# A change to a kernel

A Trainium2 kernel in raw Bass. Each change is traced through the code before it is run; then its result is given, and at the end why.

## The inputs

From the reference program:

~~~python
kernel_name = 'mk_adaln_ffn_d2_seqx_r4_0c89f5'
~~~

The reference program's inputs, by name, type and shape:

~~~text
x: float32 [4, 512, 512]
fside_BxSxS_0: float32 [4, 512, 512]
cond_512: float32 [4, 128]
L0_cond_w: float32 [512]
L0_cond_u: float32 [512]
L0_ffn_gate_w: float32 [8, 512]
L0_ffn_router_bias: float32 [8]
L0_ffn_W1: float32 [8, 512, 352]
L0_ffn_W3: float32 [8, 512, 352]
L0_ffn_W2: float32 [8, 352, 512]
L0_ffn_sw1: float32 [704, 512]
L0_ffn_sw3: float32 [704, 512]
L0_ffn_sw2: float32 [512, 704]
L1_cond_w: float32 [512]
L1_cond_u: float32 [512]
L1_ffn_gate_w: float32 [14, 512]
L1_ffn_cls_w: float32 [14, 512]
L1_ffn_extra_scale: float32 [14]
L1_ffn_extra_bias: float32 [14]
L1_ffn_wg: float32 [14, 352, 512]
L1_ffn_wu: float32 [14, 352, 512]
L1_ffn_wd: float32 [14, 512, 352]
L1_ffn_sg: float32 [704, 512]
L1_ffn_su: float32 [704, 512]
L1_ffn_sd: float32 [512, 704]
~~~

## The kernel

This version passes the check below. Parts that the changes do not touch are left out, as marked.

~~~python
from contextlib import ExitStack
import numpy as np
import concourse.bass as bass
from concourse import mybir
P = 128
B, T, D = 4, 512, 512
N = B * T
NT = N // P
C = D // P
F = 352
FC = -(-F // P)
EXPERTS = (8, 14)
K = 2
SLOTS = tuple(N * K // P + e for e in EXPERTS)
UP = C * 2 * F
WC = UP + FC * D
PIECES = ((0, UP // 2), (UP // 2, UP), (UP, WC))
NP, UPP = len(PIECES), 2
UP_PIECES, DOWN_PIECES = range(UPP), range(UPP, NP)
EM, SM = max(EXPERTS), max(SLOTS)
LAYERS = len(EXPERTS)
NW = LAYERS * B * C
AHEAD_X = 4
SLOT_UNITS = (NT * 2 + EXPERTS[0] - 4) // 4
SLOT_ROUNDS = SLOT_UNITS // 2
LATE = (3, 2, 2)
assert NW // 2 + SLOT_UNITS + sum(LATE) == NW and SLOT_UNITS % 2
E30 = float(np.float32(np.exp(np.float32(30.0))))
def build(nc, x, kt, cond, wdec, ub, gates, bias, scale1, wts, out):
    f32, i32, f32r = mybir.dt.float32, mybir.dt.int32, mybir.dt.float32r
    ALU, ACT, AX = mybir.AluOpType, mybir.ActivationFunctionType, mybir.AxisListType
    ds = bass.ds
    ctx = ExitStack()
    with ctx:
        def sb(name, shape, dt=f32):
            return ctx.enter_context(nc.sbuf_tensor(name, shape, dt))
        def ps(name):
            return ctx.enter_context(nc.psum_tensor(name, [P, 512], f32))
        def sem(name):
            return ctx.enter_context(nc.semaphore(name))
        base_d = nc.dram_tensor("base_d", [N + P, D], f32, kind="Internal").ap()
        x1_d = nc.dram_tensor("x1_d", [N + P, D], f32, kind="Internal").ap()
        acc_d = (x1_d, out)
        xacc = sb("xacc", [P, NT, D])
        ratio = sb("ratio", [P, B, C, T])
        raw = sb("raw", [P, WC])
        w_hi = sb("w_hi", [P, 2 * WC], f32r)
        w_lo = sb("w_lo", [P, 2 * WC], f32r)
        ident = sb("ident", [P, P])
        before = sb("before", [P, P])
        ones = sb("ones", [P, P])
        bTs = sb("bTs", [P, 4 * D])
        bT = [bTs[:, i * D:(i + 1) * D] for i in range(4)]
        xs = bT
        xTh = [sb(f"xTh{i}", [P, C * P], f32r) for i in range(2)]
        xTl = [sb(f"xTl{i}", [P, C * P], f32r) for i in range(2)]
        g = [sb(f"g{i}", [P, FC * P]) for i in range(2)]
        gTh = sb("gTh", [P, FC * P], f32r)
        gTl = sb("gTl", [P, FC * P], f32r)
        yb = [sb(f"yb{i}", [P, D]) for i in range(2)]
        btok = yb
        kb = [sb(f"kb{i}", [P, T]) for i in range(2)]
        ek = [sb(f"ek{i}", [P, T]) for i in range(2)]
        euk = [sb(f"euk{i}", [P, T]) for i in range(2)]
        ekv, eukv = sb("ekv", [P, T]), sb("eukv", [P, T])
        fwd = sb("fwd", [P, T])
        bwd = sb("bwd", [P, T + 1])
        rec = sb("rec", [P, T])
        condb = ekv[:, :].rearrange("p (b n) -> p b n", b=B)
        wl = sb("wl", [P, LAYERS, C])
        ul = sb("ul", [P, NW])
        dec = sb("dec", [P, LAYERS, B, C])
        osc = sb("osc", [P, LAYERS, B, C])
        tf = sb("tf", [P, B])
        dfac, sfac = sb("dfac", [P, B]), sb("sfac", [P, B])
        gw = [sb("gw0", [P, C, EXPERTS[0]]), sb("gw1", [P, C, 2 * EXPERTS[1]])]
        biasb = [sb(f"biasb{l}", [P, EXPERTS[l]]) for l in range(LAYERS)]
        scaleb = sb("scaleb", [P, EXPERTS[1]])
        iota_e = sb("iota_e", [P, EM])
        rows_j = sb("rows_j", [P, NT])
        iota_s = sb("iota_s", [P, SM])
        seg = sb("seg", [P, EM, NT])
        rA, rB, rC, rD = sb("rA", [P, D]), fwd, rec, bTs
        zrow = rA
        oh = [ekv, eukv]
        both = bwd
        m16 = [sb(f"m16{i}", [P, NT]) for i in range(3)]
        cnt = [sb(f"cnt{i}", [P, EM]) for i in range(4)]
        wsel2 = sb("wsel2", [P, K * NT])
        wsel = [wsel2[:, j * NT:(j + 1) * NT] for j in range(K)]
        pos2 = sb("pos2", [P, K * NT])
        pos_i = sb("pos_i", [P, K * NT], i32)
        row_q, slot_s = sb("row_q", [P, K * NT]), sb("slot_s", [P, K * NT])
        iota_q = sb("iota_q", [P, P])
        token1 = sb("token1", [P, K, NT])
        spare1 = sb("spare1", [P, 1])
        flat_ratio = ratio[:, :, :, :].rearrange("p b c t -> p (b c t)")
        in_row = flat_ratio[:, 0:K * NT * P].rearrange("p (k q) -> p k q", k=K * NT)
        def in_slot(l):
            n = SLOTS[l]
            return flat_ratio[:, K * NT * P:K * NT * (P + 2 * n)].rearrange("p (k a s) -> p k a s", k=K * NT, a=2)
        slot_w = sb("slot_w", [P, SM])
        slot_f = sb("slot_f", [P, 2, SM])
        slot_i = sb("slot_i", [P, SM], i32)
        CHANGED, ORD, UPCODE, DOWNCODE, OTHER, BUF = range(6)
        BUF1 = 1024
        tab = sb("tab", [P, 5, SM], i32)
        tabf = sb("tabf", [P, 6, SM])
        chosen = sb("chosen", [P, EM + 2], i32)
        h1 = [ps(f"h1_{i}") for i in range(2)]
        h3 = [ps(f"h3_{i}") for i in range(2)]
        XT, GT, Y, LG = ps("XT"), ps("GT"), ps("Y"), ps("LG")
        params_in = sem("params_in")
        wkv_p_in = sem("wkv_p_in")
        xacc_in = [sem(f"xacc_in{t}") for t in range(NT)]
        consts = sem("consts")
        spare_zero = sem("spare_zero")
        dw_in = [sem(f"dw_in{p}") for p in range(NP)]
        dw_hi, dw_lo = sem("dw_hi"), sem("dw_lo")
        ex_in = [[sem(f"ex_in{l}_{p}") for p in range(NP)] for l in range(LAYERS)]
        ex_hi = [sem(f"ex_hi{l}") for l in range(LAYERS)]
        ex_lo = [sem(f"ex_lo{l}") for l in range(LAYERS)]
        xs_in = [sem(f"xs_in{i}") for i in range(AHEAD_X)]
        y_out = sem("y_out")
        raw_landed = sem("raw_landed")
        acc_out = sem("acc_out")
        k_in = [sem(f"k_in{i}") for i in range(2)]
        base_out = [sem(f"base_out{i}") for i in range(2)]
        h1_ps, h3_ps = sem("h1_ps"), sem("h3_ps")
        silu_sb = sem("silu_sb")
        g_sb = sem("g_sb")
        gT_ps = sem("gT_ps")
# ... lines 133 to 151 left out
        U = [0, 2 * NT + SLOTS[0]]
        X = [0, 2 * NT + SLOTS[0]]
        V = [0, NT + SLOTS[0]]
        W = [0, 3 * NP]
        def static_buffer(m):
            return WC if m // NP % 3 == 1 else 0
        PARTS = {0: (("fin", 1),), 1: (("x", 0),), 2: (("fin", 2),), 3: (("x", 1),), 4: (("fin", 3),),
                 5: (("x", 2),), 7: (("fin", 4), ("x", 3))}
        LAST = {0: (("fin", 1), ("fin", 2), ("fin", 3))}
        AHEAD = 5
        def parts(b, k):
            table = LAST if b == B - 1 else PARTS
            before_k = sum(len(table.get(i, ())) for i in range(k))
            return [(kind, j, b * 8 + (AHEAD + before_k + n)) for n, (kind, j) in enumerate(table.get(k, ()))]
        block = ctx.enter_context(nc.Block())
        @block.sync
        def _(sp):
            def load_w(l, e, p, loaded):
                lo, hi = PIECES[p]
                sp.dma_start(raw[:, lo:hi], wts[l][ds(e, 1), :, lo:hi].rearrange("e p n -> (e p) n")).then_inc(loaded[p], 16)
            def load_x(l, t):
                sp.dma_start(xacc[:, t, :], (x, x1_d)[l][t * P:(t + 1) * P, :]).then_inc(xacc_in[t], 16)
            def store_base(l, t, q):
                sp.wait_ge(xT_sb, q + (2 * NT * l + 1))
                sp.dma_start(base_d[t * P:(t + 1) * P, :], btok[t % 2][:, :]).then_inc(base_out[t % 2], 16)
            def store_acc(l, t):
                sp.wait_ge(y_added, NT * l + t + 2)
                sp.dma_start(acc_d[l][t * P:(t + 1) * P, :], xacc[:, t, :]).then_inc(acc_out, 16)
            def load_ahead(l, s, pieces):
                changed = sp.value_load(tab[0:1, CHANGED, ds(s, 1)])
                with sp.If(changed > 0):
                    o = sp.value_load(tab[0:1, ORD, ds(s, 1)], min_val=0, max_val=EM - 1)
                    e = sp.value_load(chosen[0:1, ds(o + 2, 1)], min_val=0, max_val=EXPERTS[l] - 1)
                    for p in pieces:
                        sp.wait_ge(ex_lo[l], o * NP + (p + 2))
                        load_w(l, e, p, ex_in[l])
            for l in range(LAYERS):
                E, NS = EXPERTS[l], SLOTS[l]
                if l == 0:
                    sp.dma_start(condb, cond.rearrange("p (b n) -> p b n", b=B)).then_inc(wkv_p_in, 16)
                    sp.dma_start(wl[:, :, :], wdec.rearrange("p (l c) -> p l c", l=LAYERS)).then_inc(wkv_p_in, 16)
                    sp.dma_start(ul[:, :], ub).then_inc(wkv_p_in, 16)
                    for p in range(NP):
                        load_w(l, E, p, dw_in)
                    for t in range(4):
                        load_x(l, t)
                    for i in range(2):
                        sp.dma_start(gw[i][:, :, :], gates[i].rearrange("p (c e) -> p c e", c=C)).then_inc(params_in, 16)
                        sp.dma_start(biasb[i][:, :], bias[i]).then_inc(params_in, 16)
                    sp.dma_start(scaleb[:, :], scale1).then_inc(params_in, 16)
                else:
                    o = sp.value_load(tab[0:1, ORD, SLOTS[0] - 1:SLOTS[0]], min_val=0, max_val=EM - 1)
                    for p in range(NP):
                        sp.wait_ge(ex_in[0][p], o * 16 + 32)
                        load_w(l, E, p, dw_in)
                    sp.wait_ge(acc_out, 16 * NT)
                    sp.wait_ge(y_out, 16 * SLOTS[0])
                    for t in range(4):
                        load_x(l, t)
                for p in range(NP):
                    sp.wait_ge(dw_lo, W[l] + p + 1)
                    load_w(l, E + 1, p, dw_in)
                for t in range(4, NT):
                    load_x(l, t)
                if l == 0:
                    sp.wait_ge(consts, 1)
                    for d in (base_d, *acc_d):
                        sp.dma_start(d[N:N + P, :], zrow[:, :]).then_inc(spare_zero, 16)
                store_base(l, 0, 4)
                for b in range(B):
                    for k in range(8):
                        for kind, j, q in parts(b, k):
                            if kind == "fin":
                                store_base(l, b * 4 + j, q)
                        if k % 2:
                            store_acc(l, b * 4 + k // 2)
                        if b == B - 1 and k == 5:
                            sp.wait_ge(routed, l + 1)
                            first = sp.value_load(chosen[0:1, 0:1], min_val=0, max_val=E - 1)
                            for p in range(NP):
                                sp.wait_ge(dw_lo, W[l] + NP + p + 1)
                                load_w(l, first, p, dw_in)
                second = sp.value_load(chosen[0:1, 1:2], min_val=0, max_val=E - 1)
                for p in range(NP):
                    sp.wait_ge(dw_lo, W[l] + 2 * NP + p + 1)
                    load_w(l, second, p, ex_in[l])
                load_ahead(l, 0, UP_PIECES)
                with sp.Fori(0, NS - 1) as s:
                    load_ahead(l, s, DOWN_PIECES)
                    load_ahead(l, s + 1, UP_PIECES)
                load_ahead(l, NS - 1, DOWN_PIECES)
            sp.wait_ge(y_out, 16 * (SLOTS[0] + SLOTS[1]))
            sp.wait_ge(acc_out, 16 * NT * LAYERS)
            sp.wait_ge(spare_zero, 48)
        @block.gpsimd
        def _(pool):
            for n in range(2):
                pool.dma_start(kb[n][:, :], kt[n, :, :]).then_inc(k_in[n], 16)
            nc.gpsimd.memset(zrow[:, :], 0.0).then_inc(consts, 1)
            nc.gpsimd.memset(ones[:, :], 1.0).then_inc(consts, 1)
            nc.gpsimd.memset(ident[:, :], 0.0).then_inc(consts, 1)
            pool.wait_ge(consts, 3)
            nc.gpsimd.affine_select(out=ident[:, :], in_=ident[:, :], compare_op=ALU.not_equal, fill=1.0, base=0,
                                    pattern=[[-1, P]], channel_multiplier=1).then_inc(consts, 1)
            nc.gpsimd.affine_select(out=before[:, :], in_=ones[:, :], compare_op=ALU.is_gt, fill=0.0, base=0,
                                    pattern=[[1, P]], channel_multiplier=-1).then_inc(consts, 1)
            def iota(dst, pattern, base=0, by_row=0):
                nc.gpsimd.iota(dst, pattern, base=base, channel_multiplier=by_row,
                               allow_small_or_imprecise_dtypes=True).then_inc(consts, 1)
            iota(iota_e[:, :], [[1, EM]])
            iota(rows_j[:, :], [[P, NT]])
            iota(iota_s[:, :], [[1, SM]], 1)
            iota(seg[:, :, :], [[0, EM], [1, NT]])
            iota(iota_q[:, :], [[1, P]])
            iota(token1[:, :, :], [[0, K], [P, NT]], 1, 1)
            iota(spare1[:, :], [[1, 1]], N + 1, 1)
            def clamp(n, par):
                pool.wait_ge(exp_k, n + 1)
                pool.sem_inc(pool_on, 1)
                nc.gpsimd.tensor_scalar(ek[par][:, :], ek[par][:, :], E30, None, ALU.min).then_inc(min_k, 1)
                pool.wait_ge(exp_u, n + 1)
                pool.sem_inc(pool_on, 1)
                nc.gpsimd.tensor_scalar(euk[par][:, :], euk[par][:, :], E30, None, ALU.min).then_inc(min_u, 1)
            def products(n, par, load=True):
                pool.wait_ge(min_k, n + 1)
                if not (isinstance(n, int) and n == 0):
                    pool.wait_ge(wkv, n)
                nc.gpsimd.tensor_tensor(ekv[:, :], ek[par][:, :], kb[par][:, :], ALU.mult).then_inc(kv, 1)
                pool.wait_ge(min_u, n + 1)
                nc.gpsimd.tensor_tensor(eukv[:, :], euk[par][:, :], kb[par][:, :], ALU.mult).then_inc(ukv, 1)
                if load:
                    pool.wait_ge(ukv, n + 1)
                    pool.wait_ge(kv, n + 1)
                    pool.dma_start(kb[par][:, :], kt[ds(n + 2, 1), :, :].rearrange("n p t -> (n p) t")).then_inc(k_in[par], 16)
            def add_den(n, par):
                pool.wait_ge(min_u, n + 1)
                pool.wait_ge(den_sum, n + 1)
                nc.gpsimd.tensor_tensor(rec[:, :], rec[:, :], euk[par][:, :], ALU.add).then_inc(den, 1)
            def add_num(n):
                pool.wait_ge(num_sum, n + 1)
                pool.wait_ge(ukv, n + 1)
                nc.gpsimd.tensor_tensor(fwd[:, :], fwd[:, :], eukv[:, :], ALU.add).then_inc(num, 1)
            def gather(l, s):
                if s < AHEAD_X:
                    pool.wait_ge(slots_known, l + 1)
                    pool.wait_ge(x_lo, V[l] + NT)
                    pool.wait_ge(xT_ps, X[l] + 2 * NT)
                    for par in range(2):
                        pool.wait_ge(base_out[par], 16 * (NT // 2) * (l + 1))
                else:
                    pool.wait_ge(xT_ps, X[l] + 2 * NT + s - AHEAD_X + 1)
                if l == 0 and s == 0:
                    pool.wait_ge(spare_zero, 48)
                nc.gpsimd.indirect_dma_start(xs[s % AHEAD_X], None, base_d[:, :],
                                             bass.IndirectOffsetOnAxis(ap=slot_i[:, s:s + 1], axis=0)).then_inc(xs_in[s % AHEAD_X], 16)
            def add_rows(l, s):
                pool.wait_ge(y_copied, l * SLOTS[0] + s + 1)
                if s == 0:
                    pool.wait_ge(acc_out, 16 * NT * (l + 1))
                if l or s:
                    pool.wait_ge(y_out, 16 * (l * SLOTS[0] + s))
                nc.gpsimd.indirect_dma_start(acc_d[l][:, :], bass.IndirectOffsetOnAxis(ap=slot_i[:, s:s + 1], axis=0),
                                             yb[s % 2][:, :], None, compute_op=ALU.add).then_inc(y_out, 16)
# ... lines 315 to 320 left out
            for l in range(LAYERS):
                NS = SLOTS[l]
# ... lines 323 to 325 left out
                    if s + AHEAD_X < NS:
                        gather(l, s + AHEAD_X)
                    if s:
                        add_rows(l, s - 1)
                    n, k = NW // 2 + (s - 2) // 4, (s - 2) % 4
                    if l == 0 and 2 <= s < 2 + 4 * SLOT_UNITS:
                        if k == 0:
                            products(n, n % 2, load=n + 2 < NW)
                        elif k == 1:
                            add_den(n, n % 2)
                        elif k == 2:
                            add_num(n)
                            clamp(n + 1, (n + 1) % 2)
                add_rows(l, NS - 1)
                if l == 0:
                    for n in range(NW - sum(LATE), NW):
                        products(n, n % 2, load=n + 2 < NW)
                        add_den(n, n % 2)
                        add_num(n)
                        if n + 1 < NW:
                            clamp(n + 1, (n + 1) % 2)
            o = pool.value_load(tab[0:1, ORD, NS - 1:NS], min_val=0, max_val=EM - 1)
            for p in range(NP):
                pool.wait_ge(ex_in[LAYERS - 1][p], o * 16 + 32)
                pool.sem_inc(raw_landed, 1)
        @block.scalar
        def _(act):
            def exps(n, par):
                act.wait_ge(k_in[par], 16 * (n // 2 + 1) if isinstance(n, int) else n * 8 + (16 - 8 * par))
                if not (isinstance(n, int) and n < 2):
                    act.wait_ge(wkv, n - 1)
                nc.scalar.activation(ek[par][:, :], kb[par][:, :], ACT.Exp).then_inc(exp_k, 1)
                nc.scalar.activation(euk[par][:, :], kb[par][:, :], ACT.Exp, bias=ul[:, ds(n, 1)]).then_inc(exp_u, 1)
            def part(l, kind, t, j, q):
                if kind == "x":
                    act.wait_ge(xT_ps, q + (X[l] + 1))
                    if t >= 4:
                        act.wait_ge(x_lo, t + (V[l] - 3))
                    nc.scalar.activation(bT[j], XT[:, :], ACT.Tanh, scale=0.5).then_inc(xT_sb, 1)
                else:
                    act.wait_ge(xT_ps, q + (X[l] + 1))
                    par = j % 2
                    if t >= 2:
                        act.wait_ge(base_out[par], 16 * (l * NT // 2 + t // 2))
                    elif l:
                        act.wait_ge(y_out, 16 * SLOTS[0])
                    nc.scalar.activation(btok[par][:, :], XT[:, :], ACT.Copy).then_inc(xT_sb, 1)
            def split_tile(l, t, j):
                act.wait_ge(bT_sb, t + (NT * l + 1))
                if t >= 2:
                    act.wait_ge(h3_ps, t * 2 + (U[l] - 1))
                elif l:
                    act.wait_ge(h3_ps, U[l])
                nc.scalar.activation(xTh[j % 2][:, :], bT[j % 4], ACT.Copy).then_inc(x_hi, 1)
            def silu(u, par):
                act.wait_ge(h1_ps, u + 1)
                nc.scalar.activation(g[par][:, 0:F], h1[par][:, 0:F], ACT.Silu).then_inc(silu_sb, 1)
            def split_g(u):
                act.wait_ge(gT_ps, u + 1)
                nc.scalar.activation(gTh[:, :], GT[:, 0:FC * P], ACT.Copy).then_inc(gT_hi, 1)
            def split_slot(l, s, par):
                act.wait_ge(xT_ps, s + (X[l] + 2 * NT + 1))
                if isinstance(s, int) and s == 0:
                    act.wait_ge(h3_ps, U[l] + 2 * NT - 2)
                else:
                    act.wait_ge(h3_ps, s + (U[l] + 2 * NT - 1))
                nc.scalar.activation(xTh[par][:, :], XT[:, :], ACT.Copy).then_inc(x_hi, 1)
            def copy_y(l, s, par, first=False):
                act.wait_ge(unit_done, U[l] + 2 * NT + s + 1)
                if first:
                    act.wait_ge(base_out[par], 16 * (NT // 2) * (l + 1))
                    act.wait_ge(slots_known, l + 1)
                else:
                    act.wait_ge(y_out, 16 * l * SLOTS[0] + 16 * (s - 1))
                nc.scalar.activation(yb[par][:, :], Y[:, :], ACT.Copy, scale=slot_w[:, ds(s, 1)]).then_inc(y_copied, 1)
            def static_hi(m):
                p, (lo, hi), at = m % NP, PIECES[m % NP], static_buffer(m)
                act.wait_ge(dw_in[p], 16 * (m // NP + 1))
                nc.scalar.activation(w_hi[:, at + lo:at + hi], raw[:, lo:hi], ACT.Copy).then_inc(dw_hi, 1)
            def changed(s):
                return act.value_load(tab[0:1, CHANGED, ds(s, 1)])
            def split_w(l, s, pieces, is_changed):
                with act.If(is_changed > 0):
                    o = act.value_load(tab[0:1, ORD, ds(s, 1)], min_val=0, max_val=EM - 1)
                    at = act.value_load(tab[0:1, OTHER, ds(s, 1)], min_val=0, max_val=WC)
                    for p in pieces:
                        lo, hi = PIECES[p]
                        act.wait_ge(ex_in[l][p], o * 16 + 16)
                        act.sem_inc(act_on, 1)
                        nc.scalar.activation(w_hi[:, ds(at + lo, hi - lo)], raw[:, lo:hi], ACT.Copy).then_inc(ex_hi[l], 1)
            act.wait_ge(wkv_p_in, 48)
            nc.scalar.activation(wl[:, :, :], wl[:, :, :], ACT.Exp).then_inc(astep, 1)
            act.wait_ge(astep, 1)
            nc.scalar.activation(wl[:, :, :], wl[:, :, :], ACT.Exp, scale=-1.0).then_inc(astep, 1)
            act.wait_ge(step, 1)
            nc.scalar.activation(tf[:, :], tf[:, :], ACT.Tanh, scale=0.5).then_inc(astep, 1)
            for n in range(2):
                exps(n, n)
            for l in range(LAYERS):
                NS = SLOTS[l]
                if l:
                    act.wait_ge(unit_done, U[l])
                    for m in range(NP):
                        static_hi(W[l] + m)
                    for t in range(4):
                        part(l, "x", t, t, t)
                else:
                    for m in range(NP):
                        static_hi(m)
                    exps(2, 0)
                    for t in range(2):
                        part(l, "x", t, t, t)
                    for m in range(NP, 2 * NP - 1):
# ... lines 439 to 450 left out
                def batch(b):
                    for k in range(8):
# ... lines 453 to 467 left out
                        if l == 0 and k % 2 == 0 and not last:
                            exps(b * C + (C + k // 2 + 1), (k // 2 + 1) % 2)
                        for n, at in enumerate(((0, 0), (0, 3), (0, 6), (1, 0), (1, 4), (2, 0)), NW - sum(LATE) + 1):
                            if l and at == (b, k):
                                exps(n, n % 2)
                        if last and k == 0:
                            route(l)
                def route(l):
                    n = NT * EXPERTS[l]
                    act.wait_ge(rt_dve, 3 * l + 1)
                    if l == 0:
                        nc.scalar.activation(rB[:, 0:n], rA[:, 0:n], ACT.Tanh, scale=0.5).then_inc(rt_act, 1)
                    else:
                        nc.scalar.activation(rB[:, 0:n].rearrange("p (t e) -> p t e", t=NT),
                                             rA[:, 0:2 * n].rearrange("p (t e) -> p t e", t=NT)[:, :, EM:], ACT.Tanh, scale=0.5).then_inc(rt_act, 1)
                        act.wait_ge(rt_dve, 6)
                        nc.scalar.activation(rB[:, 0:n], rB[:, 0:n], ACT.Exp).then_inc(rt_act, 1)
# ... lines 485 to 530 left out
        def _(dve):
            done = {"n": 0}
            def link(ins):
                done["n"] += 1
                ins.then_inc(step, 1)
                dve.wait_ge(step, done["at"] + done["n"])
            done["at"] = 0
            def enter(i, per_round):
                done["base"], done["outer"], done["n"] = done["n"], done["at"], 0
                done["at"] = i * per_round + done["base"]
            def leave(rounds, per_round):
                assert done["n"] == per_round, done["n"]
                done["at"], done["n"] = done["outer"], done["base"] + rounds * per_round
            flat_dec = dec[:, :, :, :].rearrange("p l b c -> p (l b c)")
            flat_osc = osc[:, :, :, :].rearrange("p l b c -> p (l b c)")
            WKV_LINKS = 5
            def wkv_part(n, par, q, part):
                dec_n, osc_n = flat_dec[:, ds(n, 1)], flat_osc[:, ds(n, 1)]
                if part in (1, 3):
                    src = ek[par] if part == 1 else ekv
# ... lines 551 to 570 left out
                else:
                    dve.wait_ge(num, n + 1)
                    nc.vector.scalar_tensor_tensor(flat_ratio[:, ds(q * T, T)], fwd[:, :], osc_n, rec[:, :],
                                                   ALU.mult, ALU.mult).then_inc(wkv, 1)
            def finish(l, t, b, j):
                dve.wait_ge(xT_sb, use_x(t, b, j) + (2 * NT * l + 1))
                if l == 0:
                    dve.wait_ge(wkv, b * C + C)
                else:
                    dve.wait_ge(wkv, NW // 2 + b * C + C)
                nc.vector.scalar_tensor_tensor(bT[j].rearrange("p (c t) -> p c t", c=C), bT[j].rearrange("p (c t) -> p c t", c=C), 1.0,
                                               ratio[:, ds(b, 1), :, j * P:(j + 1) * P].rearrange("p a c t -> p (a c) t"),
                                               ALU.add, ALU.mult).then_inc(bT_sb, 1)
            def use_x(t, b, j):
                if t < 4:
                    return t
                return (b - 1) * 8 + (AHEAD + (1, 3, 5, 7)[j])
            def split_tile(l, t, j):
                dve.wait_ge(x_hi, t + (V[l] + 1))
                nc.vector.tensor_tensor(xTl[j % 2][:, :], bT[j % 4], xTh[j % 2][:, :].bitcast(f32), ALU.subtract).then_inc(x_lo, 1)
            def split_slot(l, s, par):
                dve.wait_ge(x_hi, s + (V[l] + NT + 1))
                nc.vector.tensor_tensor(xTl[par][:, :], XT[:, :], xTh[par][:, :].bitcast(f32), ALU.subtract).then_inc(x_lo, 1)
            def split_g(u):
                dve.wait_ge(gT_hi, u + 1)
                nc.vector.tensor_tensor(gTl[:, :], GT[:, 0:FC * P], gTh[:, :].bitcast(f32), ALU.subtract).then_inc(gT_lo, 1)
            def static_lo(m):
                p, (lo, hi), at = m % NP, PIECES[m % NP], static_buffer(m)
                dve.wait_ge(dw_hi, m + 1)
                nc.vector.tensor_tensor(w_lo[:, at + lo:at + hi], raw[:, lo:hi],
                                        w_hi[:, at + lo:at + hi].bitcast(f32), ALU.subtract).then_inc(dw_lo, 1)
            def changed(s):
                return dve.value_load(tab[0:1, CHANGED, ds(s, 1)])
            def split_w(l, s, pieces, is_changed):
                with dve.If(is_changed > 0):
                    o = dve.value_load(tab[0:1, ORD, ds(s, 1)], min_val=0, max_val=EM - 1)
                    at = dve.value_load(tab[0:1, OTHER, ds(s, 1)], min_val=0, max_val=WC)
                    for p in pieces:
                        lo, hi = PIECES[p]
                        dve.wait_ge(ex_hi[l], o * NP + (p + 1))
                        nc.vector.tensor_tensor(w_lo[:, ds(at + lo, hi - lo)], raw[:, lo:hi],
                                                w_hi[:, ds(at + lo, hi - lo)].bitcast(f32), ALU.subtract).then_inc(ex_lo[l], 1)
            def gate(u, par):
                dve.wait_ge(silu_sb, u + 1)
                dve.wait_ge(h3_ps, u + 1)
                nc.vector.tensor_tensor(g[par][:, 0:F], g[par][:, 0:F], h3[par][:, 0:F], ALU.mult).then_inc(g_sb, 1)
            def add_shared(l, t):
                dve.wait_ge(unit_done, U[l] + 2 * t + 2)
                dve.wait_ge(xacc_in[t], 16 * (l + 1))
                nc.vector.tensor_tensor(xacc[:, t, :], xacc[:, t, :], Y[:, :], ALU.add).then_inc(y_added, 1)
            v3 = lambda l, a: a[:, 0:NT * EXPERTS[l]].rearrange("p (t e) -> p t e", t=NT)
            wide = lambda l, a: a[:, :].rearrange("p (t a) -> p t a", a=1).to_broadcast([P, NT, EXPERTS[l]])
            row = lambda l, a: a[:, 0:EXPERTS[l]].rearrange("p (a e) -> p a e", a=1).to_broadcast([P, NT, EXPERTS[l]])
            def route_scores(l):
                E = EXPERTS[l]
                n = NT * E
                a3, b3, c3 = v3(l, rA), v3(l, rB), v3(l, rC)
                dve.wait_ge(logits, NT * (l + 1))
                if l == 0:
                    dve.wait_ge(spare_zero, 48)
                    nc.vector.tensor_copy(rA[:, 0:n], LG[:, 0:n]).then_inc(rt_dve, 1)
                    dve.wait_ge(rt_act, 1)
                    link(nc.vector.tensor_scalar(b3, b3, 0.5, 0.5, ALU.mult, ALU.add))
                    link(nc.vector.tensor_tensor(a3, b3, row(0, biasb[0]), ALU.add))
# ... lines 635 to 650 left out
            def route_choose(l, j):
                a3, b3, c3 = v3(l, rA), v3(l, rB), v3(l, rC)
                link(nc.vector.tensor_reduce(m16[0][:, :], a3, AX.X, ALU.max))
                link(nc.vector.tensor_tensor(c3, a3, wide(l, m16[0]), ALU.is_equal))
                link(nc.vector.tensor_scalar(c3, c3, -float(EM), float(EM), ALU.mult, ALU.add))
                link(nc.vector.tensor_tensor(c3, c3, row(l, iota_e), ALU.add))
                link(nc.vector.tensor_reduce(m16[1][:, :], c3, AX.X, ALU.min))
# ... lines 658 to 664 left out
                if l == 0 and j + 1 == K:
                    link(nc.vector.tensor_tensor(m16[0][:, :], wsel[0], wsel[1], ALU.add))
                    link(nc.vector.tensor_scalar(m16[0][:, :], m16[0][:, :], 1e-12, None, ALU.max))
                    link(nc.vector.reciprocal(m16[1][:, :], m16[0][:, :]))
                    nc.vector.tensor_tensor(wsel[0], wsel[0], m16[1][:, :], ALU.mult)
                    link(nc.vector.tensor_tensor(wsel[1], wsel[1], m16[1][:, :], ALU.mult))
            te = lambda l, a: a[:, 0:NT * EXPERTS[l]].rearrange("p (t e) -> p t e", t=NT)
            et = lambda l, a: a[:, 0:NT * EXPERTS[l]].rearrange("p (e t) -> p e t", e=EXPERTS[l])
            def place_tables(l):
                E, NS = EXPERTS[l], SLOTS[l]
                over = lambda a, n: a[:, 0:E].rearrange("p (a e) -> p a e", a=1).to_broadcast([P, n, E])
                by_slot = lambda n: iota_s[:, 0:n].rearrange("p (s a) -> p s a", a=1).to_broadcast([P, n, E])
                counts, ntiles, ends, filled = cnt
                dve.wait_ge(rt_pe, 2 * l + 1)
                link(nc.vector.tensor_copy(et(l, rA), LG[:, 256:256 + NT * E].rearrange("p (t e) -> p e t", t=NT)))
                link(nc.vector.tensor_tensor_scan(rC[:, 0:NT * E], seg[:, :, :].rearrange("p e t -> p (e t)")[:, 0:NT * E],
                                                  rA[:, 0:NT * E], 0.0, ALU.mult, ALU.add))
                link(nc.vector.tensor_copy(counts[:, 0:E], et(l, rC)[:, :, NT - 1]))
                link(nc.vector.tensor_tensor(et(l, rB), counts[:, 0:E].rearrange("p (e a) -> p e a", a=1).to_broadcast([P, E, NT]),
                                             rows_j[:, :].rearrange("p (a t) -> p a t", a=1).to_broadcast([P, E, NT]), ALU.is_gt))
                link(nc.vector.tensor_reduce(ntiles[:, 0:E], et(l, rB), AX.X, ALU.add))
                link(nc.vector.tensor_tensor_scan(ends[:, 0:E], ones[:, 0:E], ntiles[:, 0:E], 0.0, ALU.mult, ALU.add))
                link(nc.vector.tensor_scalar(counts[:, 0:E], ntiles[:, 0:E], 1.0, None, ALU.min))
                link(nc.vector.tensor_tensor_scan(filled[:, 0:E], ones[:, 0:E], counts[:, 0:E], 0.0, ALU.mult, ALU.add))
                NO = EM + 2
                ro = rD[:, 0:NO * E].rearrange("p (s e) -> p s e", s=NO)
                link(nc.vector.tensor_tensor(ro, by_slot(NO), over(filled, NO), ALU.is_gt))
                link(nc.vector.tensor_reduce(rB[:, 0:NO], ro, AX.X, ALU.add))
                nc.vector.tensor_scalar(chosen[:, :], rB[:, 0:NO], float(E - 1), None, ALU.min)
                rs = rD[:, 0:NS * E].rearrange("p (s e) -> p s e", s=NS)
                link(nc.vector.tensor_tensor(rs, by_slot(NS), over(ends, NS), ALU.is_gt))
                link(nc.vector.tensor_tensor(rs, rs, over(counts, NS), ALU.mult))
                link(nc.vector.tensor_reduce(rB[:, 0:NS], rs, AX.X, ALU.add))
                link(nc.vector.tensor_scalar(filled[:, E - 1:E], filled[:, E - 1:E], -1.0, None, ALU.add))
                order, changed = tabf[:, ORD, 0:NS], tabf[:, CHANGED, 0:NS]
                link(nc.vector.tensor_scalar(order, rB[:, 0:NS], filled[:, E - 1:E], None, ALU.min))
                nc.vector.memset(tabf[:, CHANGED, 0:1], 0.0)
                link(nc.vector.tensor_tensor(tabf[:, CHANGED, 1:NS], tabf[:, ORD, 1:NS], tabf[:, ORD, 0:NS - 1], ALU.subtract))
                link(nc.vector.tensor_scalar(rB[:, 0:NS], changed, -2.0, 1.0, ALU.mult, ALU.add))
                link(nc.vector.tensor_tensor_scan(tabf[:, BUF, 0:NS], rB[:, 0:NS], changed, 0.0, ALU.mult, ALU.add))
                nc.vector.tensor_scalar(tabf[:, OTHER, 0:NS], tabf[:, BUF, 0:NS], -float(WC), float(WC), ALU.mult, ALU.add)
                link(nc.vector.tensor_scalar(rB[:, 0:NS], iota_s[:, 0:NS], ends[:, E - 1:E], None, ALU.is_le))
                link(nc.vector.tensor_scalar(tabf[:, DOWNCODE, 0:NS], order, float(NP), 1.0, ALU.mult, ALU.add))
                link(nc.vector.tensor_scalar(tabf[:, UPCODE, 0:NS], tabf[:, DOWNCODE, 0:NS], float(UPP - NP), 1.0, ALU.add, ALU.max))
                for r in (UPCODE, DOWNCODE):
                    link(nc.vector.scalar_tensor_tensor(tabf[:, r, 0:NS], tabf[:, BUF, 0:NS], float(BUF1), tabf[:, r, 0:NS], ALU.mult, ALU.add))
                    link(nc.vector.tensor_tensor(tabf[:, r, 0:NS], tabf[:, r, 0:NS], rB[:, 0:NS], ALU.mult))
                link(nc.vector.memset(tabf[:, CHANGED, 0:1], 1.0))
                nc.vector.tensor_copy(tab[:, :, 0:NS], tabf[:, 0:BUF, 0:NS]).then_inc(routed, 1)
                link(nc.vector.tensor_tensor(ntiles[:, 0:E], ends[:, 0:E], ntiles[:, 0:E], ALU.subtract))
            def place_tokens(l):
                E = EXPERTS[l]
# ... lines 717 to 730 left out
            def each(a, n):
                return a[:, :].rearrange("p (k a) -> p k a", a=1).to_broadcast([P, K * NT, n])
            def mark_rows(l):
                link(nc.vector.tensor_tensor(in_row, iota_q[:, :].rearrange("p (a q) -> p a q", a=1).to_broadcast([P, K * NT, P]),
                                             each(row_q, P), ALU.is_equal))
            def mark_slots(l):
                NS = SLOTS[l]
                by_token, by_weight = in_slot(l)[:, :, 0, :], in_slot(l)[:, :, 1, :]
                link(nc.vector.scalar_tensor_tensor(by_token, iota_s[:, 0:NS].rearrange("p (a s) -> p a s", a=1).to_broadcast([P, K * NT, NS]),
                                                    -1.0, each(slot_s, NS), ALU.add, ALU.is_equal))
                link(nc.vector.tensor_tensor(by_weight, by_token, each(wsel2, NS), ALU.mult))
                nc.vector.tensor_tensor(by_token, by_token, each(token1[:, :, :].rearrange("p k t -> p (k t)"), NS),
                                        ALU.mult).then_inc(rt_dve, 1)
            def know_slots(l):
                NS = SLOTS[l]
                dve.wait_ge(rt_pe, 2 * l + 2)
                spare, token = slot_f[:, 0, 0:NS], slot_f[:, 1, 0:NS]
                nc.vector.tensor_copy(slot_w[:, 0:NS], LG[:, NS:2 * NS])
                nc.vector.tensor_scalar(spare, LG[:, 0:NS], 0.0, None, ALU.is_equal)
                link(nc.vector.tensor_scalar(token, LG[:, 0:NS], -1.0, None, ALU.add))
                link(nc.vector.scalar_tensor_tensor(token, spare, spare1[:, :], token, ALU.mult, ALU.add))
                nc.vector.tensor_copy(slot_i[:, 0:NS], token).then_inc(slots_known, 1)
# ... lines 753 to 763 left out
            over_c = lambda a: a[:, :].rearrange("p (b a) -> p b a", a=1).to_broadcast([P, B, C])
            for l in range(LAYERS):
                nc.vector.tensor_tensor(dec[:, l, :, :], over_c(dfac),
                                        wl[:, l, :].rearrange("p (a c) -> p a c", a=1).to_broadcast([P, B, C]), ALU.mult)
# ... lines 768 to 777 left out
            def late_turns(b, turn):
                todo = LATE[b] * 7
                return range(todo * min(turn, 14) // 14, todo * min(turn + 1, 14) // 14)
            turns = [range(2 * i, 2 * (i + 1)) for i in range(14)] + [range(0)] * 2
            for l in range(LAYERS):
                NS = SLOTS[l]
# ... lines 784 to 794 left out
                def wkv_turn(b, turn):
                    if l == 0:
                        first, parts_of = b * C + C, turns[turn]
                    else:
                        first, parts_of = NW - sum(LATE[b:]), late_turns(b, turn)
                    for i in parts_of:
                        n = first + i // 7
                        wkv_part(n, n % 2, n - l * NW // 2, i % 7 + 1)
# ... lines 803 to 884 left out
        def _(pe):
            def part(l, kind, t, j, q):
# ... lines 887 to 891 left out
                if kind == "x":
                    pe.wait_ge(xacc_in[t], 16 * (l + 1))
                    src = xacc[:, t, :]
                else:
                    n = EXPERTS[0] if l == 0 else 2 * EXPERTS[1]
                    pe.wait_ge(bT_sb, t + (NT * l + 1))
                    src = bT[j % 4]
                    for c in range(C):
                        last = nc.tensor.matmul(LG[:, ds(t * n, n)], src[:, c * P:(c + 1) * P], gw[l][:, c, :], start=(c == 0), stop=(c == C - 1))
                    last.then_inc(logits, 1)
                for c in range(C):
                    last = nc.tensor.transpose(XT[:, c * P:(c + 1) * P], src[:, c * P:(c + 1) * P], ident[:, :])
                last.then_inc(xT_ps, 1)
            def up(par, xpar, buf):
                for ps_, off, s in ((h1, 0, h1_ps), (h3, F, h3_ps)):
                    for c in range(C):
                        at = buf * WC + c * 2 * F + off
                        hi, lo = (a[xpar][:, c * P:(c + 1) * P] for a in (xTh, xTl))
                        nc.tensor.matmul(ps_[par][:, 0:F], hi, w_hi[:, at:at + F], start=(c == 0), stop=False)
                        nc.tensor.matmul(ps_[par][:, 0:F], hi, w_lo[:, at:at + F], start=False, stop=False)
                        last = nc.tensor.matmul(ps_[par][:, 0:F], lo, w_hi[:, at:at + F], start=False, stop=(c == C - 1))
                    last.then_inc(s, 1)
            def transpose_g(u, par):
                pe.wait_ge(g_sb, u + 1)
                for j in range(FC):
                    last = nc.tensor.transpose(GT[:, j * P:(j + 1) * P], g[par][:, j * P:(j + 1) * P], ident[:, :])
                last.then_inc(gT_ps, 1)
            def down(u, buf, first, last_of):
                at = lambda j: buf * WC + UP + j * D
                for j in range(FC):
                    hi = gTh[:, j * P:(j + 1) * P]
                    nc.tensor.matmul(Y[:, :], hi, w_hi[:, at(j):at(j) + D], start=(first and j == 0), stop=False)
                    nc.tensor.matmul(Y[:, :], hi, w_lo[:, at(j):at(j) + D], start=False, stop=False)
                pe.wait_ge(gT_lo, u + 1)
                for j in range(FC):
                    last = nc.tensor.matmul(Y[:, :], gTl[:, j * P:(j + 1) * P], w_hi[:, at(j):at(j) + D],
                                            start=False, stop=(last_of and j == FC - 1))
                last.then_inc(unit_done, 1)
            def transpose_slot(l, s, at):
                pe.wait_ge(xs_in[at], (s - at) * (16 // AHEAD_X) + (16 + 16 * (l * SLOTS[0] // AHEAD_X)))
                if isinstance(s, int) and s == 0:
                    pe.wait_ge(xT_sb, 2 * NT * (l + 1))
                else:
                    pe.wait_ge(x_lo, s + (V[l] + NT))
                for c in range(C):
                    last = nc.tensor.transpose(XT[:, c * P:(c + 1) * P], xs[at][:, c * P:(c + 1) * P], ident[:, :])
                last.then_inc(xT_ps, 1)
            pe.wait_ge(consts, 12)
            pe.wait_ge(params_in, 80)
            for l in range(LAYERS):
                NS = SLOTS[l]
# ... lines 943 to 947 left out
                def weights(n):
                    pe.wait_ge(dw_lo, W[l] + n)
                def shared_up(u, k, t):
                    if k % 2 == 0:
                        pe.wait_ge(x_lo, t + (V[l] + 1))
                    up(k % 2, k // 2 % 2, k % 2)
                def batch(b):
                    last = b == B - 1
                    for k in range(8):
                        u = b * 8 + (U[l] + k)
                        todo = parts(b, k)
                        if last and k == 7:
                            pe.wait_ge(rt_dve, 3 if l == 0 else 8)
                            NS = SLOTS[l]
# ... lines 962 to 982 left out
                        if last and k == 1:
                            pe.wait_ge(rt_dve, 2 if l == 0 else 7)
                            n = NT * EXPERTS[l]
                            nc.tensor.matmul(LG[:, 0:n], before[:, :], both[:, 0:n], start=True, stop=True)
                            nc.tensor.matmul(LG[:, 256:256 + n], ones[:, :], both[:, 0:n], start=True, stop=True).then_inc(rt_pe, 1)
# ... lines 988 to 994 left out
                def load(row, s):
                    return pe.value_load(tab[0:1, row, ds(s, 1)])
                def slot_up(s, par, code):
                    pe.wait_ge(x_lo, s + (V[l] + NT + 1))
# ... lines 999 to 1052 left out
def pack_experts(up, gate, down):
    e = up.shape[0]
    both = np.concatenate([gate, up], axis=2).reshape(e, C, P, 2 * F).transpose(0, 2, 1, 3).reshape(e, P, UP)
    padded = np.zeros((e, FC * P, D), np.float32)
    padded[:, :F] = down
    low = padded.reshape(e, FC, P, D).transpose(0, 2, 1, 3).reshape(e, P, FC * D)
    return np.ascontiguousarray(np.concatenate([both, low], axis=2))
def kernel(x, fside_BxSxS_0, cond_512, L0_cond_w, L0_cond_u, L0_ffn_gate_w, L0_ffn_router_bias, L0_ffn_W1,
# ... lines 1061 to 1067 left out
    rep = lambda v, n: np.ascontiguousarray(np.broadcast_to(np.tile(a(v), n), (P, n * a(v).size)))
# ... lines 1069 to 1071 left out
    ins = {
        "x": a(x).reshape(N, D),
        "kt": np.ascontiguousarray(np.concatenate([k] * LAYERS)),
        "cond": rep(a(cond_512).reshape(-1), 1),
        "wdec": np.ascontiguousarray(np.concatenate([chan(L0_cond_w), chan(L1_cond_w)], axis=1)),
# ... lines 1077 to 1092 left out
    ap = {n: nc.dram_tensor(f"in_{n}", v.shape, mybir.dt.float32, kind="ExternalInput").ap() for n, v in ins.items()}
    out = nc.dram_tensor("out_x", (N + P, D), mybir.dt.float32, kind="ExternalOutput").ap()
# ... lines 1095 to 1099 left out
~~~

## The check

Each version is built for the chip and then run in the instruction-level simulator with its race detector on. The run must end, and the outputs must be finite and agree with the reference within bounds. A version can fail by a data race, a semaphore race, a deadlock, NaN or inf, wrong values, a read of memory that it has not written, or a refusal by the build. The simulator fills memory that was never written with NaN and refuses most reads of bytes that still belong to an earlier tile.

## Change 1, to the kernel above

~~~diff
--- before.py
+++ after.py
@@ -41,9 +41,11 @@
         base_d = nc.dram_tensor("base_d", [N + P, D], f32, kind="Internal").ap()
         x1_d = nc.dram_tensor("x1_d", [N + P, D], f32, kind="Internal").ap()
         acc_d = (x1_d, out)
-        xacc = sb("xacc", [P, NT, D])
+        xacc_raw = sb("xacc_raw", [P, NT * D + WC])
+        xacc = xacc_raw[:, 0:NT * D].rearrange("p (t d) -> p t d", t=NT)
+        raw = xacc_raw[:, NT * D:NT * D + WC]
+        RAW1 = NT * D - WC
         ratio = sb("ratio", [P, B, C, T])
-        raw = sb("raw", [P, WC])
         w_hi = sb("w_hi", [P, 2 * WC], f32r)
         w_lo = sb("w_lo", [P, 2 * WC], f32r)
         ident = sb("ident", [P, P])
@@ -106,7 +108,7 @@
         BUF1 = 1024
         tab = sb("tab", [P, 5, SM], i32)
         tabf = sb("tabf", [P, 6, SM])
-        chosen = sb("chosen", [P, EM + 2], i32)
+        chosen = sb("chosen", [P, EM + 3], i32)
         h1 = [ps(f"h1_{i}") for i in range(2)]
         h3 = [ps(f"h3_{i}") for i in range(2)]
         XT, GT, Y, LG = ps("XT"), ps("GT"), ps("Y"), ps("LG")
@@ -181,10 +183,14 @@
                 changed = sp.value_load(tab[0:1, CHANGED, ds(s, 1)])
                 with sp.If(changed > 0):
                     o = sp.value_load(tab[0:1, ORD, ds(s, 1)], min_val=0, max_val=EM - 1)
-                    e = sp.value_load(chosen[0:1, ds(o + 2, 1)], min_val=0, max_val=EXPERTS[l] - 1)
+                    e = sp.value_load(chosen[0:1, ds(o + 3, 1)], min_val=0, max_val=EXPERTS[l] - 1)
+                    at = sp.value_load(tab[0:1, OTHER, ds(s, 1)], min_val=0, max_val=WC)
                     for p in pieces:
+                        lo, hi = PIECES[p]
                         sp.wait_ge(ex_lo[l], o * NP + (p + 2))
-                        load_w(l, e, p, ex_in[l])
+                        sp.wait_ge(ex_in[l][p], o * 16 + 32)
+                        sp.dma_start(xacc_raw[:, ds(at + (RAW1 + lo), hi - lo)],
+                                     wts[l][ds(e, 1), :, lo:hi].rearrange("e p n -> (e p) n")).then_inc(ex_in[l][p], 16)
             for l in range(LAYERS):
                 E, NS = EXPERTS[l], SLOTS[l]
                 if l == 0:
@@ -202,7 +208,7 @@
                 else:
                     o = sp.value_load(tab[0:1, ORD, SLOTS[0] - 1:SLOTS[0]], min_val=0, max_val=EM - 1)
                     for p in range(NP):
-                        sp.wait_ge(ex_in[0][p], o * 16 + 32)
+                        sp.wait_ge(ex_in[0][p], o * 16 + 48)
                         load_w(l, E, p, dw_in)
                     sp.wait_ge(acc_out, 16 * NT)
                     sp.wait_ge(y_out, 16 * SLOTS[0])
@@ -235,6 +241,13 @@
                 for p in range(NP):
                     sp.wait_ge(dw_lo, W[l] + 2 * NP + p + 1)
                     load_w(l, second, p, ex_in[l])
+                third = sp.value_load(chosen[0:1, 2:3], min_val=0, max_val=E - 1)
+                sp.wait_ge(acc_out, 16 * NT * (l + 1))
+                for p in range(NP):
+                    lo, hi = PIECES[p]
+                    sp.wait_ge(ex_in[l][p], 16)
+                    sp.dma_start(xacc_raw[:, RAW1 + lo:RAW1 + hi],
+                                 wts[l][ds(third, 1), :, lo:hi].rearrange("e p n -> (e p) n")).then_inc(ex_in[l][p], 16)
                 load_ahead(l, 0, UP_PIECES)
                 with sp.Fori(0, NS - 1) as s:
                     load_ahead(l, s, DOWN_PIECES)
@@ -346,7 +359,7 @@
                             clamp(n + 1, (n + 1) % 2)
             o = pool.value_load(tab[0:1, ORD, NS - 1:NS], min_val=0, max_val=EM - 1)
             for p in range(NP):
-                pool.wait_ge(ex_in[LAYERS - 1][p], o * 16 + 32)
+                pool.wait_ge(ex_in[LAYERS - 1][p], o * 16 + 48)
                 pool.sem_inc(raw_landed, 1)
         @block.scalar
         def _(act):
@@ -412,7 +425,7 @@
                         lo, hi = PIECES[p]
                         act.wait_ge(ex_in[l][p], o * 16 + 16)
                         act.sem_inc(act_on, 1)
-                        nc.scalar.activation(w_hi[:, ds(at + lo, hi - lo)], raw[:, lo:hi], ACT.Copy).then_inc(ex_hi[l], 1)
+                        nc.scalar.activation(w_hi[:, ds(at + lo, hi - lo)], xacc_raw[:, ds(at + (RAW1 + lo), hi - lo)], ACT.Copy).then_inc(ex_hi[l], 1)
             act.wait_ge(wkv_p_in, 48)
             nc.scalar.activation(wl[:, :, :], wl[:, :, :], ACT.Exp).then_inc(astep, 1)
             act.wait_ge(astep, 1)
@@ -608,7 +621,7 @@
                     for p in pieces:
                         lo, hi = PIECES[p]
                         dve.wait_ge(ex_hi[l], o * NP + (p + 1))
-                        nc.vector.tensor_tensor(w_lo[:, ds(at + lo, hi - lo)], raw[:, lo:hi],
+                        nc.vector.tensor_tensor(w_lo[:, ds(at + lo, hi - lo)], xacc_raw[:, ds(at + (RAW1 + lo), hi - lo)],
                                                 w_hi[:, ds(at + lo, hi - lo)].bitcast(f32), ALU.subtract).then_inc(ex_lo[l], 1)
             def gate(u, par):
                 dve.wait_ge(silu_sb, u + 1)
@@ -686,7 +699,7 @@
                 link(nc.vector.tensor_tensor_scan(ends[:, 0:E], ones[:, 0:E], ntiles[:, 0:E], 0.0, ALU.mult, ALU.add))
                 link(nc.vector.tensor_scalar(counts[:, 0:E], ntiles[:, 0:E], 1.0, None, ALU.min))
                 link(nc.vector.tensor_tensor_scan(filled[:, 0:E], ones[:, 0:E], counts[:, 0:E], 0.0, ALU.mult, ALU.add))
-                NO = EM + 2
+                NO = EM + 3
                 ro = rD[:, 0:NO * E].rearrange("p (s e) -> p s e", s=NO)
                 link(nc.vector.tensor_tensor(ro, by_slot(NO), over(filled, NO), ALU.is_gt))
                 link(nc.vector.tensor_reduce(rB[:, 0:NO], ro, AX.X, ALU.add))
~~~

### Trace

1. The diff, hunk by hunk.
 - Allocation: `xacc_raw` is [P, NT*D + WC]; `xacc` and `raw` become views; `RAW1 = NT * D - WC`.
 - `chosen` goes from EM+2 to EM+3 columns.
 - `load_ahead`: index `o + 3`, a new register `at` from `OTHER`, a wait on `ex_in`, and a DMA to a register-held place in `xacc_raw`.
 - Layer 1 start on SP: `o * 16 + 32` becomes `o * 16 + 48`.
 - SP after `second`: a `third` expert goes into `xacc_raw[:, RAW1...]` behind `acc_out` and `ex_in >= 16`.
 - Pool tail: the `ex_in` wait becomes `+ 48`.
 - `split_w` on act and dve reads `xacc_raw` at `at + RAW1 + lo`.
 - `NO = EM + 3`.

2. Sizes. UP = 4*2*352 = 2816, FC = 3, WC = 2816 + 1536 = 4352. NT*D = 16*512 = 8192, so RAW1 = 3840 and `xacc_raw` has 12544 columns. With `at` = 0 the staging buffer is [3840, 8192), which is the second half of tile 7 and tiles 8 to 15 of `xacc`. With `at` = WC it is [8192, 12544), exactly `raw`. The top end is 3840 + 4352 + 4352 = 12544, inside the tensor. SBUF grows only by one int32 column of `chosen`. The later step is inside the row, so partitions still come from dim 0, as the Trainium skill (SBUF) requires.

3. Which buffer does each order use? `tabf[:, BUF]` is scanned from 0.0 while `CHANGED[0]` is still 0.0, so BUF is 0 for order 0, 1 for order 1, 0 for order 2. `OTHER` = WC - WC*BUF, hence WC, 0, WC. The split at order o reads the staged expert o+1 through `OTHER`.
 - o=0: `at` = WC, so it reads `raw`; `second` was loaded by `load_w` into `raw`. These match.
 - o=1: `at` = 0, so it reads from 3840; `third` was loaded to `RAW1 + lo`. These match.
 - o=2: `at` = WC, so it reads `raw`; `load_ahead` at o=0 put `chosen[3]` there with `at` = WC. These match.
 - A middle trip, o=5: `at` = 0, expert 6; it was loaded at o=3, whose `at` is 0, from `chosen[6]`. These match.

4. Counts on `ex_in[l][p]`. Second gives 16, third 32, the load at o=0 gives 48, the load at order o gives (o+3)*16. The split waits `o * 16 + 16`: 16 for second, 32 for third, 48 for o=2. Can a later DMA's partial increments satisfy an earlier wait? The skill's DMA page warns of this for two DMAs in flight on one semaphore. Third is issued only after `sp.wait_ge(ex_in[l][p], 16)`, and the load at o only after `o * 16 + 32`, which is the sum of everything issued before it (second, third and o loads). One DMA is in flight per semaphore at any time, so each threshold means full landing.

5. The end totals. With last order o there are o+1 loads from `load_ahead` plus two, that is (o+3)*16 = o*16 + 48. Both the SP wait at layer 1 and the pool wait are changed to that. No load is left in flight at either point.

6. Does the load at order o overwrite data still being split? `sp.wait_ge(ex_lo[l], o * NP + (p + 2))` is the existing guard. Its constant is one above the p+1 used on `ex_hi`. `DOWNCODE = o*NP + 1`, with 1 at order 0, implies a base of one on `ex_lo`; the increment itself is in lines left out. With that base the wait means that piece p of order o has been subtracted by dve, and dve waited on `ex_hi` for the act copy. Both readers of that piece of `at` are therefore finished, and the load goes to the very same `at`. The other buffer holds expert o+2 and is untouched.

7. Third against `xacc`. Its bytes belong to tiles 7 to 15. Writers are `load_x` and `add_shared`; readers are the PE transposes, `add_shared` and `store_acc`. SP waits `acc_out >= 16 * NT * (l + 1)`: 256 in layer 0, 512 in layer 1, each the full total of stores issued by then, so no partial sum can reach it. Each store waited on `y_added`, which follows `unit_done` for that tile; PE's transposition of the tile feeds `finish`, the up products and then that `unit_done`. Every older access precedes the DMA.

8. Can that new wait hang? All 16 `store_acc` calls are issued in the batch loop above it on SP, and they need `y_added` only, the same completion `add_rows` already needs at s=0. Their progress requires no later SP instruction. `split_w` at o=0 needs only `second`, issued before the wait. The new `ex_in` wait concerns DMAs already issued. No cycle appears.

9. Layer 1 against leftovers in the tail. `load_x(1, t)` for t = 0..3 covers columns 0..2047, clear of 3840. Tiles 4 to 15 come after more `dw_lo` waits. Before them SP has passed the `ex_lo` waits in `load_ahead` for every changed slot, up to `load_ahead(l, NS - 1, DOWN_PIECES)`, so all splits of layer 0 have read. It has also passed `ex_in[0][p] >= o * 16 + 48`, so the unused final loads into the tail have landed. `load_w(l, E, p, dw_in)` into `raw` sits behind the same two facts. A race of `load_x` with expert staging is closed by those lines.

10. Are layer 1's own stores disturbed? The tail is overwritten in layer 1 only after 512 on `acc_out`, meaning all stores to `out` have landed. `add_rows` works on DRAM and `yb`, not `xacc`. The final SP wait on `acc_out` is unaffected.

11. `chosen` and its index. `ds(o + 3, 1)` reaches EM + 2 = 16 at o = 13; size 17. `NO` = 17 needs `iota_s` columns 0..16 of SM = 46, `rD` columns 17*14 = 238 of 2048, and `rB` 17 of 512. The output [P, 17] matches `rB[:, 0:NO]`. Values are capped at E-1, so `ds(third, 1)` stays among the real experts even when few are used. `third` and `at` are read after the `routed` wait; `chosen` is written before `tab`, whose copy of rows 0..4 includes `OTHER` and carries the increment.

12. Legality. The DMA is issued from SP (HWDGE), f32 to f32 with no cast or transpose, with a register start in SBUF. The skill's DMA page puts the SBUF base in entry 0 of the DGE table, in keeping with such a destination. Offsets are in whole fp32 elements, so aligned. Pieces are [128, 1408] or [128, 1536], far from descriptor limits. Act and dve already use register offsets for `w_hi` and `w_lo`. All tensor inputs of the subtract start at partition 0. `xacc[:, t, :]` on the rearranged view gives the same [P, D] operand as before. One more SP register is needed; nothing printed shows it running out.

13. Weighing: the riskiest new access is the DMA of `third` over the tail of `xacc`, closed by `sp.wait_ge(acc_out, 16 * NT * (l + 1))`; its reverse, layer 1's `load_x`, is closed by the `ex_lo` and `o * 16 + 48` waits. Buffers, orders and counts agree on every trip followed. What remains is the builder's handling of a register-placed SBUF destination and the left-out slot loops. The forecast is a pass.

Verdict before the run: it passes the check (chance of passing: 83 in 100).

### Result

The version passed the check. It also gave the right result on a Trainium2 chip.

## Why change 1 passed

A near version failed with a semaphore race:

~~~text
SemaphoreRace: Activation (I-2882) waits for semaphore $125 ex_in0_0 >= 16, which can be met by SP (I-195) (incremented it to 16) and also by SP (I-222) (incremented it to 32): on hardware the wait may pass after either.
~~~

From that version to this one:

~~~diff
--- before.py
+++ after.py
@@ -189,4 +189,5 @@
                         lo, hi = PIECES[p]
                         sp.wait_ge(ex_lo[l], o * NP + (p + 2))
+                        sp.wait_ge(ex_in[l][p], o * 16 + 32)
                         sp.dma_start(xacc_raw[:, ds(at + (RAW1 + lo), hi - lo)],
                                      wts[l][ds(e, 1), :, lo:hi].rearrange("e p n -> (e p) n")).then_inc(ex_in[l][p], 16)
@@ -245,4 +246,5 @@
                 for p in range(NP):
                     lo, hi = PIECES[p]
+                    sp.wait_ge(ex_in[l][p], 16)
                     sp.dma_start(xacc_raw[:, RAW1 + lo:RAW1 + hi],
                                  wts[l][ds(third, 1), :, lo:hi].rearrange("e p n -> (e p) n")).then_inc(ex_in[l][p], 16)
~~~

The riskiest place is the semaphore `ex_in[l][p]`, because the change lets SP have two expert loads outstanding where `raw` alone used to allow one. In the parent, `load_ahead` waited for `ex_lo` at `o * NP + (p + 2)`. That wait meant the only staged piece had landed and been split before its successor was issued. With two buffers, the same `ex_lo` wait covers order o's piece and says nothing of the expert already loading into the other half.

The near version lacks two waits. Its message has Activation waiting for `ex_in0_0 >= 16`, met by SP I-195 (to 16) and I-222 (to 32). By the counts 16 and 32 these are the piece 0 loads of `second` and `third`, the first two DMAs on that semaphore. The Trainium skill's DMA page gives the rule: a DMA's engines each add to the semaphore as they finish, so two DMAs in flight on one semaphore can fill each other's count.

`sp.wait_ge(ex_in[l][p], 16)` holds `third` back until `second` has landed. `sp.wait_ge(ex_in[l][p], o * 16 + 32)` does the same for every later load: second, third and o earlier loads make (o + 2) * 16. Reuse of the `xacc` tail rests on `sp.wait_ge(acc_out, 16 * NT * (l + 1))`, which is 256, then 512.

The trace in hindsight. The forecast was right. Step 4 decided it: it named the in-flight rule, recounted 16, 32 and (o + 3) * 16, and quoted the very two waits that the near version lacks. Step 6 rested on an `ex_lo` increment in left-out lines and inferred its base of one from `DOWNCODE`, which is consistent with the printed constants. The result settles step 13's open doubt: the register-placed SBUF destination built, and the version gave the right result on a chip. It also clears the left-out slot loops for this run.

To carry over. When a second staging buffer lets another DMA be issued before the first is consumed, check that each load on a shared semaphore is ordered after every wait that does not count it, or after the increments which that wait counts, as a wait for the full count of all earlier loads ensures; a consumer's release of one buffer does not show that the other load has landed.
